# A change to a kernel

A Trainium2 kernel in raw Bass. Each change is traced through the code before it is run; then its result is given, and at the end why.

## The inputs

The reference program's inputs, by name, type and shape:

~~~text
x: float32 [16, 256, 256]
ctx_1024: float32 [16, 256, 256]
L0_xattn_igate_kernel: float32 [768, 8]
L0_xattn_igate_bias: float32 [8]
L0_xattn_fgate_kernel: float32 [768, 8]
L0_xattn_fgate_bias: float32 [8]
L0_xattn_outnorm_weight: float32 [8, 32]
L0_ffn_w12: float32 [8, 1024, 256]
L0_ffn_w3: float32 [8, 256, 512]
L0_ffn_gate_w: float32 [8, 256]
~~~

## The kernel

This version passes the check below. Parts that the changes do not touch are left out, as marked.

~~~python
from contextlib import ExitStack
import numpy as np
import concourse.bass as bass
from concourse import mybir
ALU = mybir.AluOpType
ACT = mybir.ActivationFunctionType
AX = mybir.AxisListType
F32 = mybir.dt.float32
F32R = mybir.dt.float32r
BF16 = mybir.dt.bfloat16
F16 = mybir.dt.float16
I32 = mybir.dt.int32
U32 = mybir.dt.uint32
P = 128
B, S, E = 16, 256, 256
NH, DH = 8, 32
NE, HID = 8, 512
TOPK = 2
NC = S // P
NK = E // P
HG = P // DH
NG = NH // HG
DV = DH + 1
WIDE = 3
N = B * S
NT = N // P
TILES = (N * TOPK + NE * (P - 1)) // P
LANES = TILES + TILES % 2
ROWS = N + 2 * P
ROW = E + NE
KH = HID // P
# ... lines 32 to 39 left out
HALF = P // 2
# ... lines 41 to 45 left out
PIECES = NE * NK * 2
KEPT = PIECES - B
def wait(eng, sem, value):
    if isinstance(value, int) and value <= 0:
        return
    eng.wait_ge(sem, value)
# ... lines 52 to 58 left out
def build(nc, x, ctx, ctxv, ctxT, gkq, gkk, gkv, ibias, fbias, onw, w12T, w3T, gateT, ident, lgc, rmc, trib, iota, lanes, codes, places, floors, spares, out):
# ... lines 60 to 68 left out
    table_t = table[0:N, 0:E].rearrange("(b c p) e -> b p c e", c=NC, p=P)
    with ExitStack() as stack:
        def sb(name, shape, dt=F32, on=None):
            return (on or stack).enter_context(nc.sbuf_tensor(name, shape, dt))
# ... lines 73 to 78 left out
        w12h = sb("w12h", [P, NE, NK, 2 * HID], F32R)
        w12l = sb("w12l", [P, NE, NK, 2 * HID], F32R)
# ... lines 81 to 84 left out
        scores = sb("scores", [P, NT, NE])
        etab = sb("etab", [P, TILES], I32)
        clear = sb("clear", [P, TILES], I32)
        index = sb("index", [P, TILES], U32)
# ... lines 89 to 92 left out
        wst = [sb(f"wst{i}", [P, HID], on=early) for i in range(2)]
# ... lines 94 to 99 left out
        flat_l = w12l[:].rearrange("p e k h -> p (e k h)")
        def room(flat_, at, width):
            return flat_[:, at * HID:at * HID + width].bitcast(F32)
        def kept(flat_, b):
            return flat_[:, bass.ds((b + KEPT) * HID, HID)].bitcast(F32).rearrange("p (k s) -> p k s", k=NK)
# ... lines 105 to 109 left out
        mv1 = [sb(f"mv1_{i}", [P, NC, 2], on=a) for i in range(4)]
        lnv1 = [sb(f"lnv1_{i}", [P, NC], on=a) for i in range(4)]
        rs1 = [sb(f"rs1_{i}", [P, NC], on=a) for i in range(4)]
        parts = sb("parts", [P, 2, PARTS, S], BF16, on=a)
        zrow = sb("zrow", [P, ROW], on=a)
        FREE = KEPT // 2
        X1 = [room(flat_h, FREE + i, HID).rearrange("p (c e) -> p c e", c=NC) for i in range(4)]
        Q1 = [room(flat_h, FREE + 4 + i, HID).rearrange("p (c e) -> p c e", c=NC) for i in range(2)]
        dcol = room(flat_h, FREE + 6, HID).rearrange("p (a s) -> p a s", a=4)
        zeros = room(flat_h, FREE + 7, S)
        gi, gf, fa, fm, fe, fl, lsg, cs, g, M, negM, mx = (
            room(flat_l, FREE, KEPT // 2 * HID)[:, n * S:(n + 1) * S] for n in range(12))
        rest = room(flat_l, FREE + 6, 2 * HID).rearrange("p (a q s) -> p a q s", a=2, q=PARTS - 1)
        m = ExitStack()
        KN = [sb(f"kn{i}", [P, E], on=m) for i in range(2)]
        AUG = [sb(f"aug{i}", [P, NC, NH, DV], on=m) for i in range(2)]
        VW = [sb(f"vw{i}", [P, NH, DV], on=m) for i in range(2)]
        D, C = (sb(n, [P, 2, HG * P], on=m) for n in ("d", "c"))
        X = [sb(f"x3_{i}", [P, NC, NH, DH], on=m) for i in range(2)]
        TOT = [sb(f"tot{i}", [P, NC * NH, DV], on=m) for i in range(2)]
        X2N = [sb(f"x2n{i}", [P, NC, E], on=m) for i in range(2)]
        X2T = sb("x2t", [P, NC * NK, P], on=m)
        wabs, wden, least, mu, var, z, lnz, sc = (
            sb(n, [P, NC * NH], on=m) for n in ("wabs", "wden", "least", "mu", "var", "z_", "lnz", "sc"))
        st3 = sb("st3", [P, NC, 6], on=m)
        mv3 = sb("mv3", [P, NC, 2], on=m)
        lnv3 = sb("lnv3", [P, NC], on=m)
        rs3 = sb("rs3", [P, NC], on=m)
        nb3 = sb("nb3", [P, NC], on=m)
        m.close()
# ... lines 140 to 146 stand in the diff
            return sb(name, [P, w], dt, on=r)
        m1, m2, first, ex, den2, p1, p2, zer = (
            rt(n, NT) for n in ("m1", "m2", "first", "ex", "den2", "p1", "p2", "zer"))
        ta, tb, oh1, oh2, s2, pw, cum, slotS = (
            rt(n, SCN) for n in ("ta", "tb", "oh1", "oh2", "s2", "pw", "cum", "slotS"))
        abf = rt("abf", SCN, BF16)
        slot = rt("slot", TOPK * NT)
        j16, p16 = (rt(n, TOPK * NT, BF16) for n in ("j16", "p16"))
        sloti, sj, sp_ = (rt(n, TOPK * NT, I32) for n in ("sloti", "sj", "sp_"))
        nef, base = rt("nef", NE), rt("base", NE + 1)
        nei, neb = rt("nei", NE, I32), rt("neb", NE, I32)
        OHP = [sb(f"ohp{i}", [P, P, NI], F16, on=r) for i in range(TURNS)]
        OHN = [sb(f"ohn{i}", [P, LANES, NI], F16, on=r) for i in range(TURNS)]
        SAME = [sb(f"same{i}", [P, LANES, NI], F16, on=r) for i in range(TURNS)]
        lane16, code = sb("lane16", [P, P, NI], BF16, on=r), rt("code", TOPK * NT, F16)
        place, ge, past = rt("place", 1), rt("ge", NE - 1), rt("past", 1)
        wrap = rt("wrap", TILES)
        fil, count, turns = rt("fil", TILES), rt("count", TILES), rt("turns", TILES)
        floor16, spare = rt("floor16", TILES), rt("spare", TILES)
        r.close()
        XG = [sb(f"xg{i}", [P, ROW], on=f) for i in range(NX)]
        XH = [sb(f"xh{i}", [P, NK, P], F32R, on=f) for i in range(2)]
        XL = [sb(f"xl{i}", [P, NK, P], F32R, on=f) for i in range(2)]
        SG = [sb(f"sg{i}", [P, HID], on=f) for i in range(2)]
        HD = [sb(f"hd{i}", [P, HID], on=f) for i in range(2)]
        HTH = [sb(f"hth{i}", [P, KH, P], F32R, on=f) for i in range(2)]
        HTL = [sb(f"htl{i}", [P, KH, P], F32R, on=f) for i in range(2)]
        W3H = [sb(f"w3h{i}", [P, KH * E], F32R, on=f) for i in range(2)]
        W3L = [sb(f"w3l{i}", [P, KH * E], F32R, on=f) for i in range(2)]
        MINUS = [t[:, n * HID:(n + 1) * HID] for t in W3H + W3L for n in range(2)]
        YS = [sb(f"ys{i}", [P, E], on=f) for i in range(2)]
        PC = [sb(f"pc{i}", [P, 1], on=f) for i in range(NX)]
        f.close()
        def sems(*names):
            return tuple(sem(n) for n in names)
        def two(name):
            return [sem(f"{name}_{i}") for i in range(2)]
        consts_in, zero_rows, zero_out = sems("consts_in", "zero_rows", "zero_out")
        dve_carrier, pool_carrier = sems("dve_carrier", "pool_carrier")
        gate_out = two("gate_out")
        x1_in, ct1_in = ([sem(f"{n}_{i}") for i in range(4)] for n in ("x1_in", "ct1_in"))
        ln1_steps, ln1_log, ln1_rstd, q_ready, eps_set = sems(
            "ln1_steps", "ln1_log", "ln1_rstd", "q_ready", "eps_set")
        qT_psum, qT_ready, gates_psum, gates_ready, gc_ready = sems(
            "qT_psum", "qT_ready", "gates_psum", "gates_ready", "gc_ready")
        pair_in, pair_dve, pair_act, m_parts, g_parts, g_there, g_rest, parts_out = sems(
            "pair_in", "pair_dve", "pair_act", "m_parts", "g_parts", "g_there", "g_rest", "parts_out")
        abs_ready, log_ready, g_ready, dcol_ready, cols_psum, cols_ready, fm_ready = sems(
            "abs_ready", "log_ready", "g_ready", "dcol_ready", "cols_psum", "cols_ready", "fm_ready")
        wst_in, raw_in, added = two("wst_in"), two("raw_in"), two("added")
        late_in = sems(*(f"late_in_{n}" for n in range(KEPT // 2)))
        w_hi, w_lo, dcol_zero, minus_hi, late_lo = sems("w_hi", "w_lo", "dcol_zero", "minus_hi", "late_lo")
        minus_ready = sem("minus_ready")
        in3, inv3, inx, x_out, row_out = two("in3"), two("inv3"), two("inx"), two("x_out"), two("row_out")
        zeroed, late_consts, y_done, tail_steps = sems("zeroed", "late_consts", "y_done", "tail_steps")
        e_ready, d_ready, s_ready, c_ready = sems("e_ready", "d_ready", "s_ready", "c_ready")
        vw_ready, kv_psum, kvb_ready, pv_group, inter_ready = sems(
            "vw_ready", "kv_psum", "kvb_ready", "pv_group", "inter_ready")
        o0_taken, o1_taken, post_steps, cen_ready, sq_ready = sems(
            "o0_taken", "o1_taken", "post_steps", "cen_ready", "sq_ready")
        z_ready, z_log, nb_ready, sc_ready, mix_steps, x2_ready = sems(
            "z_ready", "z_log", "nb_ready", "sc_ready", "mix_steps", "x2_ready")
# ... lines 209 to 216 stand in the diff
        y_added = two("y_added")
        xg_in = [sem(f"xg_in_{i}") for i in range(NX)]
        xt_psum, xh_ready, xl_ready, up_ready, sg_ready, hd_ready = sems(
            "xt_psum", "xh_ready", "xl_ready", "up_ready", "sg_ready", "hd_ready")
        ht_psum, hth_ready, htl_ready, y_psum, ys_ready, pc_ready = sems(
            "ht_psum", "hth_ready", "htl_ready", "y_psum", "ys_ready", "pc_ready")
        w3h_ready, w3l_ready = sems("w3h_ready", "w3l_ready")
        def mixing(eng, step):
            for b in range(4):
                step(b, b % 2)
            with eng.Fori(2, B // 2 - 1) as it:
                step(it * 2, 0)
                step(it * 2 + 1, 1)
            for b in range(B - 2, B + 3):
                step(b, b % 2)
        def has(b, back):
            return not isinstance(b, int) or 0 <= b - back < B
        def expert_tiles(eng, step):
            for j in range(NX):
                step(j, j)
            with eng.Fori(1, TILES // NX) as it:
                for x in range(NX):
                    step(it * NX + x, x)
            for x in range(NX):
                step(TILES // NX * NX + x, x)
        def stages(j):
            if not isinstance(j, int):
                return True, True, True
            return j < TILES, j + 1 < TILES, j >= 1
        N_CONST, N_LATE, N_ROWS = 4, 6, 12
        W1 = KEPT // 2
        W2 = W1 + B
# ... lines 249 to 253 left out
        def three_parts(eng, ops, src, rows_, counter, base_, lo, hi):
            for q in range(lo, hi):
                from_ = src[rows_, :] if q == 0 else rest[rows_, 0, q - 1, :]
                ops.tensor_copy(parts[rows_, 0, q, :], from_).then_inc(counter, 1)
                if q + 1 < PARTS:
                    eng.wait_ge(counter, base_ + 2 * q + 1)
                    ops.tensor_tensor(rest[rows_, 0, q, :], from_, parts[rows_, 0, q, :],
                                      ALU.subtract).then_inc(counter, 1)
# ... lines 262 to 264 left out
        def _(sp):
# ... lines 266 to 270 left out
            def later_constants():
# ... lines 272 to 277 left out
                for at in (N, N + P):
                    sp.dma_start(table[at:at + P, :], zrow[:]).then_inc(zero_out, 16)
                    sp.dma_start(out[at:at + P, :], zrow[:, 0:E]).then_inc(zero_out, 16)
# ... lines 281 to 300 left out
            def load_gates(b, i):
# ... lines 302 to 304 left out
                sp.dma_start(RM[i][0:PARTS, :, :],
                             negM_dram[:, bass.ds(b * NH, NH), :]).then_inc(in3[i], 16)
# ... lines 307 to 309 left out
            for b in range(B + 1):
# ... lines 311 to 313 left out
                if 1 <= b <= B:
                    wait(sp, gates_psum, b - 4)
                    sp.dma_start(kept(flat_l, b - 1), ctxT_t[b - 1]).then_inc(ct1_in[(b - 1) % 4], 16)
                if b == 3:
                    later_constants()
                if b == 10:
                    pair_gates(0)
                if b in (12, 13):
                    sp.wait_ge(zeroed, 1)
                    load_queries(b - 12, b - 12)
                if b in (14, 15):
                    load_values(b - 14, b - 14)
            pair_rows(0)
            sp.wait_ge(parts_out, 16 * (1 + PARTS))
            for b in range(2):
                load_gates(b, b)
            pair_gates(1)
            def step(b, i):
                o = 1 - i
                if has(b, 0) and not (isinstance(b, int) and b < 2):
                    sp.wait_ge(s_ready, 2 * NG * (b - 1))
                    load_gates(b, i)
                    load_queries(b, i)
                if has(b, 2):
                    sp.wait_ge(s_ready, 2 * NG * (b - 1))
                    sp.dma_start(kept(flat_l, b - 2).rearrange("p k s -> p (k s)"),
                                 w12T[:, bass.ds((b - 2 + KEPT) * HID, HID)]).then_inc(raw_in[i], 16)
                if has(b, 2):
                    wait(sp, x_out[i], 8 * (b - 2 - i))
                    sp.dma_start(X[i][:].rearrange("p c h d -> p c (h d)"), x_t[b - 2]).then_inc(inx[i], 16)
                if has(b, 0) and not (isinstance(b, int) and b < 2):
                    sp.wait_ge(pv_group, NC * (b - 1))
                    load_values(b, i)
                if isinstance(b, int) and b == LEAD - 2:
                    pair_rows(1)
# ... lines 349 to 393 stand in the diff
            def power(out_, log_, in_, column, counter, n, ready):
                nc.scalar.activation(log_, in_, ACT.Ln, bias=eps[:, column:column + 1]).then_inc(counter, 1)
                act.wait_ge(counter, n)
                nc.scalar.activation(out_, log_, ACT.Exp, scale=-0.5).then_inc(ready, 1)
            def high(piece, src, count, arrived):
                act.wait_ge(arrived, count)
                nc.scalar.copy(flat_h[:, bass.ds(piece * HID, HID)], src).then_inc(w_hi, 1)
            def stage1(b, x):
                i, o = x % 2, 1 - x % 2
                if has(b, 0):
                    act.wait_ge(ln1_steps, K1 * (b + 1))
                    power(rs1[x][:], lnv1[x][:], mv1[x][:, :, 1], 0, ln1_log, b + 1, ln1_rstd)
                if has(b, 1):
                    a_ = b - 1
                    act.wait_ge(qT_psum, a_ + 1)
                    nc.scalar.copy(kept(flat_h, a_).rearrange("p k s -> p (k s)"), bank[o][:]).then_inc(qT_ready, 1)
                if has(b, 2):
                    a_ = b - 2
                    act.wait_ge(gates_psum, a_ + 1)
                    wait(act, gate_out[i], 8 * (a_ - i))
                    nc.scalar.copy(GS1[i][:], bank[2 + i][0:2 * NH, 0:S]).then_inc(gates_ready, 1)
                if has(b, 3):
                    a_ = b - 3
                    act.wait_ge(gates_ready, a_ + 1)
                    act.dma_start(gate_dram[a_], GS1[o][:]).then_inc(gate_out[o], 16)
                if b % 2 and has(b, 2):
                    n = (b - 3) // 2
                    high(n, wst[n % 2][:], 16 * (n // 2 + 1), wst_in[n % 2])
            def forget(part):
                rows_ = (AHEAD, REST)[part]
# ... lines 424 to 429 left out
            def gate_parts(part, lo, hi):
                rows_ = (AHEAD, REST)[part]
                for q in range(lo, hi):
                    act.wait_ge(g_rest, PARTS * part + q + 1)
                    src = g[rows_, :] if q == 0 else rest[rows_, 1, q - 1, :]
                    nc.scalar.copy(parts[rows_, 1, q, :], src).then_inc(g_parts, 1)
# ... lines 436 to 464 left out
            def step(b, i):
                o = 1 - i
                if has(b, 1):
                    act.wait_ge(pv_group, NC * (b - 1) + 1)
                    wait(act, x2_ready, b - 2)
                    nc.scalar.copy(TOT[o][:, 0:NH, :].rearrange("p h d -> p (h d)"),
# ... lines 471 to 478 left out
                if has(b, 3):
                    act.wait_ge(x2t_psum, b - 2)
                    wait(act, score_psum, b - 3)
                    nc.scalar.copy(X2T[:].rearrange("p k s -> p (k s)"), bank[7][:]).then_inc(x2t_ready, 1)
# ... lines 483 to 486 left out
                if has(b, 1):
                    act.wait_ge(cen_ready, b)
                    wait(act, row_out[o], 8 * (b - 1 - o))
# ... lines 490 to 513 left out
                if has(b, 2):
                    act.wait_ge(inter_ready, b - 1)
                    high(b - 2 + KEPT, kept(flat_l, b - 2).rearrange("p k s -> p (k s)"), 8 * (b - 2 - i) + 16,
                         raw_in[i])
                    act.wait_ge(w_hi, W1 + b - 1)
                    act.wait_ge(w_lo, W1)
                    wait(act, added[i], 8 * (b - 2 - i))
                    nc.scalar.mul(minus[i][:], kept(flat_h, b - 2).rearrange("p k s -> p (k s)"), -1.0
                                  ).then_inc(minus_ready, 1)
                if has(b, 2):
                    act.wait_ge(x2n_ready, b - 1)
                    act.dma_start(out_t[b - 2], X[i][:].rearrange("p c h d -> p c (h d)")).then_inc(x_out[i], 16)
                    act.dma_start(table_t[b - 2], X2N[i][:]).then_inc(row_out[i], 16)
            weights(0, 0)
            for b in range(B + 3):
                step(b, b % 2)
            for n in range(KEPT // 2):
                high(KEPT // 2 + n, room(flat_l, KEPT // 2 + n, HID), 16, late_in[n])
                act.wait_ge(w_hi, W2 + n + 1)
                nc.scalar.mul(MINUS[n], room(flat_h, KEPT // 2 + n, HID), -1.0).then_inc(minus_hi, 1)
            act.wait_ge(r_diff, 1)
            nc.scalar.activation(ex[:], first[:], ACT.Exp).then_inc(r_exp, 1)
            def expert(j, x):
                i, o = x % 2, 1 - x % 2
                up, ahead, down = stages(j)
                if up:
                    act.wait_ge(up_ready, 2 * j + 1)
                    wait(act, hd_ready, j - 1)
                    nc.scalar.activation(SG[i][:], bank[2 * i][:], ACT.Silu).then_inc(sg_ready, 1)
                if down:
                    act.wait_ge(ht_psum, j)
                    wait(act, y_psum, j - 2)
                    nc.scalar.copy(HTH[o][:].rearrange("p k s -> p (k s)"), bank[5][:]).then_inc(hth_ready, 1)
                if ahead:
                    act.wait_ge(xt_psum, j + 2)
# ... lines 549 to 558 stand in the diff
                act.wait_ge(xg_in[x], (16 // NX) * (j - x) + 16)
                wait(act, ys_ready, j - NX + 1)
# ... lines 561 to 567 stand in the diff
            expert_tiles(act, expert)
        @block.vector
        def _(dve):
            v = nc.vector
            v.memset(zeros, 0.0).then_inc(pair_dve, 1)
            v.memset(eps[:, 0:1], LN_EPS)
            v.memset(eps[:, 1:2], HEAD_EPS).then_inc(eps_set, 1)
            v.memset(zrow[:], 0.0).then_inc(zero_rows, 1)
            v.memset(dcol, 0.0).then_inc(dcol_zero, 1)
            dve.wait_ge(consts_in, 16 * N_CONST)
            v.tensor_tensor(gc[:], gk[:], gv[:], ALU.add).then_inc(gc_ready, 1)
            def statistics(counter, b, rows_, st_, mv_):
                for c in range(NC):
                    v.bn_stats(st_[:, c, :], rows_[:, c]).then_inc(counter, 1)
                dve.wait_ge(counter, K1 * b + NC)
                dve.sem_inc(dve_carrier, 1)
                for c in range(NC):
                    v.bn_aggr(mv_[:, c, :], st_[:, c, :]).then_inc(counter, 1)
            def stage1(b, x):
                if has(b, 0):
                    dve.wait_ge(x1_in[x], 4 * (b - x) + 16)
                    statistics(ln1_steps, b, X1[x], st1[x], mv1[x])
                if has(b, 1):
                    a_, y, o = b - 1, (x - 1) % 4, 1 - x % 2
                    dve.wait_ge(ln1_rstd, a_ + 1)
                    wait(dve, qT_psum, a_ - 1)
                    for c in range(NC):
                        ins = v.tensor_scalar(Q1[o][:, c, :], X1[y][:, c, :], mv1[y][:, c, 0:1],
                                              rs1[y][:, c:c + 1], ALU.subtract, ALU.mult)
                    ins.then_inc(q_ready, 1)
            K2 = 5
            def preactivation(part):
# ... lines 600 to 608 left out
                st.then(v.tensor_tensor(lsg[rows_, :], fm[rows_, :], fl[rows_, :], ALU.subtract))
                st.then(v.tensor_tensor_scan(cs[rows_, :], lsg[rows_, :], zeros[rows_, :], 0.0, ALU.add, ALU.add))
                st.then(v.scalar_tensor_tensor(g[rows_, :], gi[rows_, :], ib[rows_, 0:1], cs[rows_, :],
                                               ALU.add, ALU.subtract))
                dve.sem_inc(g_there, 1)
# ... lines 614 to 621 left out
            def columns(part, from_):
# ... lines 623 to 625 left out
                at = from_[:].rearrange("p (a q) -> p a q", a=4)[:, :, rows_]
                v.tensor_copy(cols[:, 0:2, lo:hi], at[:, 0:2])
                v.tensor_scalar(cols[:, 2:4, lo:hi], at[:, 2:4], NORM_EPS, LARGEST,
# ... lines 629 to 641 left out
            routing = Steps(dve, r_steps, 0)
            EARLY = NC * (B - 1)
            def te(t):
                return t[:].rearrange("p (t e) -> p t e", e=NE)
            def top2(lo, hi):
                cut = slice(lo, hi)
                io_e = io[:, 0:NE].unsqueeze(1).broadcast_to([P, hi - lo, NE])
                def over_e(t):
                    return t[:, cut].unsqueeze(2).broadcast_to([P, hi - lo, NE])
                def argmax(src, best, onehot):
                    routing.then(v.tensor_reduce(best[:, cut], src, AX.X, ALU.max))
                    routing.then(v.tensor_tensor(te(ta)[:, cut], src, over_e(best), ALU.is_equal))
                    routing.then(v.scalar_tensor_tensor(te(tb)[:, cut], te(ta)[:, cut], float(-NE), io_e,
# ... lines 655 to 664 left out
            def step(b, i):
# ... lines 666 to 670 left out
                def combine(c):
                    for r_ in range(2):
# ... lines 673 to 675 left out
                        wait(dve, pv_group, b * NC + c)
# ... lines 677 to 689 left out
                if post:
                    dve.wait_ge(inter_ready, b)
                    dve.wait_ge(pv_group, NC * b)
                    wait(dve, x2_ready, pb - 1)
                    fac = cols[:, 1, bass.ds(pb * NH, NH)].unsqueeze(2).broadcast_to([P, NH, DV])
# ... lines 695 to 703 left out
                if post:
# ... lines 705 to 709 left out
                    v.scalar_tensor_tensor(wden[:].rearrange("p (c h) -> p c h", c=NC),
                                           wabs[:].rearrange("p (c h) -> p c h", c=NC), NORM_EPS,
                                           cols[:, 2:4, bass.ds(pb * NH, NH)], ALU.add, ALU.max)
                    st.then(v.scalar_tensor_tensor(vals, heads(mu), -1.0 / DH, vals, ALU.mult, ALU.add))
                    dve.sem_inc(cen_ready, 1)
# ... lines 715 to 733 left out
                if isinstance(b, int) and b == B + 2:
                    dve.wait_ge(score_ready, B - 1)
                    dve.wait_ge(inter_ready, B)
                    top2(0, EARLY)
                if has(b, 3):
                    dve.wait_ge(score_psum, b - 2)
                    v.tensor_copy(scores[:, bass.ds((b - 3) * NC, NC), :],
                                  bank[6][:, NH * DV:NH * DV + NC * NE].rearrange("p (c e) -> p c e", c=NC)
                                  ).then_inc(score_ready, 1)
            mixing(dve, step)
            st = routing
            def over_all(t):
                return t[:].unsqueeze(2).broadcast_to([P, NT, NE])
            def probabilities():
                v.tensor_tensor(first[:], m2[:], m1[:], ALU.subtract).then_inc(r_diff, 1)
                dve.wait_ge(r_exp, 1)
                st.then(v.tensor_scalar(den2[:], ex[:], 1.0, None, ALU.add))
                st.then(v.reciprocal(p1[:], den2[:]))
                st.then(v.tensor_tensor(p2[:], ex[:], p1[:], ALU.mult))
                st.then(v.tensor_tensor(te(ta), te(oh1), over_all(p1), ALU.mult))
                st.then(v.tensor_tensor(te(tb), te(oh2), over_all(p2), ALU.mult))
                v.tensor_tensor(pw[:], ta[:], tb[:], ALU.add).then_inc(probs_ready, 1)
            def tile_experts():
                st.then(v.tensor_scalar(ge[:], base[:, 1:NE], place[:, 0:1], None, ALU.is_le))
                v.tensor_reduce(past[:], ge[:], AX.X, ALU.add).then_inc(past_ready, 1)
            def tile_turns():
                dve.wait_ge(past_psum, 1)
                st.then(v.tensor_copy(count[0:1, :], bank[3][0:1, 0:TILES]))
                st.then(v.tensor_copy(etab[0:1, :], count[0:1, :]))
                st.then(v.tensor_tensor(turns[0:1, 1:], count[0:1, 1:], count[0:1, 0:TILES - 1], ALU.not_equal))
                st.then(v.memset(clear[0:1, 0:1], 16))
                dve.wait_ge(slot_consts, 32)
                v.scalar_tensor_tensor(clear[0:1, 1:], turns[0:1, 1:], 16.0, floor16[0:1, 1:],
# ... lines 767 to 775 stand in the diff
            rank = bank[0][:, 0:SCN]
            tot = bank[0][:, SCN:2 * SCN]
            for e in range(NE):
                ins = v.tensor_tensor_scan(te(cum)[:, :, e], tot.rearrange("p (t e) -> p t e", e=NE)[:, :, e], zer[:],
                                           0.0, ALU.add, ALU.add)
            st.then(ins)
            st.then(v.tensor_scalar(nei[:], te(cum)[:, NT - 1, :], float(P - 1), None, ALU.add))
            st.then(v.tensor_scalar(neb[:], nei[:], 7, None, ALU.arith_shift_right))
            st.then(v.tensor_copy(nef[:], neb[:]))
            st.then(v.memset(base[:, 0:1], 0.0))
            st.then(v.tensor_tensor_scan(base[:, 1:], nef[:], zer[:, 0:NE], 0.0, ALU.add, ALU.add))
            st.then(v.tensor_tensor(slotS[:], cum[:], tot, ALU.subtract))
            st.then(v.tensor_tensor(slotS[:], slotS[:], rank, ALU.add))
            st.then(v.scalar_tensor_tensor(te(slotS), base[:, 0:NE].unsqueeze(1).broadcast_to([P, NT, NE]), float(P),
                                           te(slotS), ALU.mult, ALU.add))
            for k, oh in enumerate((oh1, oh2)):
                st.then(v.tensor_tensor(ta[:], oh[:], slotS[:], ALU.mult))
                st.then(v.tensor_reduce(slot[:].rearrange("p (t k) -> p t k", k=TOPK)[:, :, k], te(ta), AX.X, ALU.add))
            st.then(v.tensor_copy(sloti[:], slot[:]))
            v.tensor_scalar(sj[:], sloti[:], 7, None, ALU.arith_shift_right)
            st.then(v.tensor_scalar(sp_[:], sloti[:], P - 1, None, ALU.bitwise_and))
            v.tensor_copy(j16[:], sj[:])
            st.then(v.tensor_copy(p16[:], sp_[:]))
            def hots(m):
                i, cut = m % TURNS, slice(m * NI, (m + 1) * NI)
                def over(t, n):
                    return t[:, cut].unsqueeze(1).broadcast_to([P, n, NI])
                wait(dve, inverted, m - TURNS + 1)
                v.tensor_tensor(SAME[i][:], lane16[:, 0:LANES, :], over(j16, LANES), ALU.is_equal).then_inc(same_ready, 1)
                v.tensor_tensor(OHP[i][:], lane16[:], over(p16, P), ALU.is_equal)
                dve.wait_ge(same_ready, m + 1)
# ... lines 807 to 814 left out
            dve.wait_ge(inverted, TOPK * NT // NI)
            token = bank[1][:, 0:TILES]
            st.then(v.scalar_tensor_tensor(fil[:], token, 0.0, spare[:], ALU.is_equal, ALU.mult))
            st.then(v.tensor_scalar(wrap[:], token, 0.0, float(N + 1), ALU.is_lt, ALU.mult))
            st.then(v.scalar_tensor_tensor(count[:], token, -1.0, wrap[:], ALU.add, ALU.add))
            v.tensor_tensor(index[:], count[:], fil[:], ALU.add).then_inc(tables, 1)
            def low(j, i):
                dve.wait_ge(xh_ready, j + 1)
                wait(dve, up_ready, 2 * (j - 1))
                v.tensor_tensor(XL[i][:].rearrange("p k s -> p (k s)"), bank[4][:, 0:E],
                                XH[i][:].bitcast(F32).rearrange("p k s -> p (k s)"),
                                ALU.subtract).then_inc(xl_ready, 1)
            def expert(j, x):
                i, o = x % 2, 1 - x % 2
                up, ahead, down = stages(j)
                if down:
                    dve.wait_ge(hth_ready, j)
                    wait(dve, y_psum, j - 2)
                    v.tensor_tensor(HTL[o][:].rearrange("p k s -> p (k s)"), bank[5][:],
                                    HTH[o][:].bitcast(F32).rearrange("p k s -> p (k s)"),
                                    ALU.subtract).then_inc(htl_ready, 1)
                if up:
                    dve.wait_ge(sg_ready, j + 1)
                    dve.wait_ge(up_ready, 2 * (j + 1))
                    wait(dve, ht_psum, j - 1)
                    v.tensor_tensor(HD[i][:], SG[i][:], bank[2 * i + 1][:], ALU.mult).then_inc(hd_ready, 1)
                if ahead:
                    low(j + 1, 1 - i)
                if down:
                    dve.wait_ge(y_psum, j)
                    dve.wait_ge(pc_ready, j)
# ... lines 846 to 858 stand in the diff
        def _(pool):
            q = nc.gpsimd
            def low(piece, src, count):
                pool.wait_ge(w_hi, count)
                at = bass.ds(piece * HID, HID)
                q.tensor_tensor(flat_l[:, at], src, flat_h[:, at].bitcast(F32), ALU.subtract).then_inc(w_lo, 1)
            def load_w(piece, i, count):
                wait(pool, w_lo, count)
                pool.sem_inc(pool_carrier, 1)
                q.dma_start(wst[i][:], w12T[:, bass.ds(piece * HID, HID)]).then_inc(wst_in[i], 16)
            def gate_rests(part):
                rows_ = (AHEAD, REST)[part]
                pool.wait_ge(g_there, part + 1)
                pool.sem_inc(g_rest, 1)
                for k in range(PARTS - 1):
                    pool.wait_ge(g_parts, PARTS * part + k + 1)
                    src = g[rows_, :] if k == 0 else rest[rows_, 1, k - 1, :]
                    q.tensor_tensor(rest[rows_, 1, k, :], src, parts[rows_, 1, k, :], ALU.subtract).then_inc(g_rest, 1)
            def mask_constants(i):
                for lo, hi in ((0, PARTS), (GROWS, MROWS - 1), (MROWS - 1, MROWS)):
                    q.dma_start(LG[i][lo:hi, :, :], lgc[lo:hi, :].rearrange("q (a s) -> q a s", a=2)
                                ).then_inc(mask_rows, 16)
                for lo, hi in ((PARTS, GROWS), (GROWS, MROWS - 1), (MROWS - 1, MROWS)):
                    q.dma_start(RM[i][lo:hi, :, :], rmc[lo:hi, :].rearrange("q (h s) -> q h s", h=NH)
                                ).then_inc(mask_rows, 16)
            for i in range(2):
                q.memset(QBD[i][:], 0.0)
                ins = q.memset(KVB[i][:], 0.0)
            ins.then_inc(zeroed, 1)
            for b in range(B + 2):
                if b % 2:
                    n = (b - 1) // 2
                    if n < W1:
# ... lines 892 to 896 left out
                if b == 12:
                    pool.wait_ge(w_lo, 5)
# ... lines 899 to 901 left out
            def weighted(b, i):
                pool.wait_ge(inv3[i], loaded(b, i, LOADSV))
                wait(pool, kv_psum, b - 1)
                q.tensor_tensor(VW[i][:], AUG[i][:, 0],
                                cols[:, 0, bass.ds(b * NH, NH)].unsqueeze(2).broadcast_to([P, NH, DV]),
                                ALU.mult).then_inc(vw_ready, 1)
            def step(b, i):
                pb, o = b - 2, 1 - i
                if has(b, 2) and not (isinstance(b, int) and b == B + 1):
# ... lines 911 to 915 left out
                    for c in range(NC):
                        pool.wait_ge(mix_steps, 2 * NC * pb + c + 1)
                        if c == NC - 1:
                            pool.sem_inc(y_done, 1)
# ... lines 920 to 925 left out
                if has(b, 3):
                    pool.wait_ge(minus_ready, b - 2)
                    q.dma_start(flat_l[:, bass.ds((b - 3 + KEPT) * HID, HID)], minus[o][:],
                                accum_op=ALU.add).then_inc(added[o], 16)
# ... lines 930 to 938 left out
            for n in range(KEPT // 2):
                pool.wait_ge(minus_hi, n + 1)
                q.dma_start(flat_l[:, (W1 + n) * HID:(W1 + n + 1) * HID], MINUS[n].bitcast(F32), accum_op=ALU.add).then_inc(late_lo, 16)
            def gather(j):
# ... lines 943 to 945 left out
                q.indirect_dma_start(out=XG[x][:], out_offset=None, in_=table,
                                     in_offset=bass.IndirectOffsetOnAxis(ap=index[:, j:j + 1], axis=0)
                                     ).then_inc(xg_in[x], 16)
            def add(j):
                o = j % 2
                pool.wait_ge(ys_ready, j + 1)
                pool.wait_ge(may_add, j + 1)
                q.indirect_dma_start(out=out, out_offset=bass.IndirectOffsetOnAxis(ap=index[:, j:j + 1], axis=0),
                                     in_=YS[o][:], in_offset=None, compute_op=ALU.add).then_inc(y_added[o], 16)
            pool.wait_ge(tables, 1)
            pool.wait_ge(probs_out, 16)
            for i in range(2):
                pool.wait_ge(x_out[i], 16 * (B // 2))
                pool.wait_ge(row_out[i], 16 * (B // 2))
# ... lines 960 to 962 left out
            for j in range(TILES + 1):
                if j + NX - 1 < TILES:
# ... lines 965 to 967 left out
            for o in range(2):
                pool.wait_ge(y_added[o], 16 * ((TILES + 1 - o) // 2))
        @block.tensor
        def _(pe):
# ... lines 972 to 982 left out
            def gates(b, x):
# ... lines 984 to 990 left out
                for k in range(NK):
                    ins = mm(o, gc[:, k, :], kept(flat_l, b)[:, k, :], start=False, stop=(k == NK - 1))
# ... lines 993 to 1010 left out
            def exponents(b, i, c):
                if c == 0:
                    pe.wait_ge(in3[i], loaded(b, i, LOADS3))
                for r_ in range(2):
                    k = (b * NC + c) * 2 + r_
                    wait(pe, d_ready, k - 1)
                    for a_ in range(2):
                        at = c * P + a_ * HALF
                        ins = mm(weighs[:, r_, :].rearrange("p (n j q) -> p n j q", n=NG, j=2)[
                                     :, :, :, a_ * HALF:(a_ + 1) * HALF],
                                 LG[i][:, a_, c * P:(c + 1) * P],
                                 RM[i][:].rearrange("p (n j) s -> p n j s", n=NG)[:, :, r_ * 2:(r_ + 1) * 2, at:at + HALF],
                                 start=True, stop=True)
                    ins.then_inc(e_ready, 1)
            def scores_(b, i, c):
                wait(pe, c_ready, (b * NC + c) * 2)
                for hg in range(NG):
                    for r_ in range(2):
                        rows_ = slice(r_ * 2 * DH, (r_ + 1) * 2 * DH)
                        ins = mm(dots[:, r_, hg * 2 * P:(hg + 1) * 2 * P], kept(flat_l, b)[rows_, hg, c * P:(c + 1) * P],
# ... lines 1031 to 1033 left out
            def values(b, i, c):
# ... lines 1035 to 1040 left out
                for h in range(NH):
                    hg, j = h // HG, h % HG
                    wide = min(WIDE, (NC - c) * NH - h) * DV
                    at = (c * NH + h) * DV
                    from_ = (hg * 2 + j % 2) * P
                    ins = mm(bank[4 + c][:, h * DV:h * DV + wide], C[:, j // 2, from_:from_ + P],
                             AUG[i][:].rearrange("p c h d -> p (c h d)")[:, at:at + wide], start=True, stop=True)
                ins.then_inc(pv_group, 1)
            def step(b, i):
                main, late, o = has(b, 0), has(b, 3), 1 - i
                if main:
                    scores_(b, i, 0)
                    pe.wait_ge(vw_ready, b + 1)
                    wait(pe, score_ready, b - 3)
# ... lines 1055 to 1083 left out
                if late:
                    pe.wait_ge(x2t_ready, b - 2)
                    wait(pe, score_ready, b - 3)
                    pe.wait_ge(kvb_ready, min(HG * (b + 1), HG * B) if isinstance(b, int) else HG * (b + 1))
                    for c in range(NC):
                        at = NH * DV + c * NE
                        for k in range(NK):
                            ins = mm(bank[6][:, at:at + WIDE * DV], X2T[:, c * NK + k, :], gate_w[:, k, :],
# ... lines 1092 to 1102 left out
            pe.wait_ge(r_ones, 1)
            mm(bank[0][:, 0:SCN], tri[:, 0, :], abf[:], start=True, stop=True)
            mm(bank[0][:, SCN:2 * SCN], tri[:, 1, :], abf[:], start=True, stop=True).then_inc(r_counts, 1)
# ... lines 1106 to 1121 left out
            def expert(j, x):
                i, o = x % 2, 1 - x % 2
                up, ahead, down = stages(j)
                def half_up(half):
                    acc = bank[2 * i + half][:]
                    for k in range(NK):
                        wh = w12h[:, bass.ds(e, 1), k, half * HID:(half + 1) * HID].rearrange("p a h -> p (a h)")
                        wl = w12l[:, bass.ds(e, 1), k, half * HID:(half + 1) * HID].rearrange("p a h -> p (a h)")
# ... lines 1130 to 1133 left out
                if up:
                    e = pe.value_load(etab[0:1, bass.ds(j, 1)], min_val=0, max_val=NE - 1)
# ... lines 1136 to 1138 left out
                if down:
                    pe.wait_ge(hd_ready, j)
                    wait(pe, htl_ready, j - 1)
                    for k in range(KH):
# ... lines 1143 to 1148 left out
                if down:
                    acc = bank[6][:, 0:E]
                    pe.wait_ge(hth_ready, j)
                    pe.wait_ge(w3l_ready, j)
                    wait(pe, ys_ready, j - 1)
                    for k in range(KH):
                        mm(acc, HTH[o][:, k, :], W3L[o][:, k * E:(k + 1) * E], start=(k == 0), stop=False)
                        mm(acc, HTH[o][:, k, :], W3H[o][:, k * E:(k + 1) * E], start=False, stop=False)
                    pe.wait_ge(htl_ready, j)
                    for k in range(KH):
                        ins = mm(acc, HTL[o][:, k, :], W3H[o][:, k * E:(k + 1) * E], start=False, stop=(k == KH - 1))
                    ins.then_inc(y_psum, 1)
            pe.wait_ge(tables, 1)
            pe.wait_ge(w_lo, W1)
            for i in range(2):
                pe.wait_ge(added[i], 16 * (B // 2))
            pe.wait_ge(late_lo, 16 * (KEPT // 2))
            rows(0, 0)
            expert_tiles(pe, expert)
_OUT = (ROWS, E)
def kernel(x, ctx_1024, L0_xattn_igate_kernel, L0_xattn_igate_bias, L0_xattn_fgate_kernel,
# ... lines 1170 to 1174 left out
    a = {k: np.asarray(v) for k, v in dict(
        x=x, ctx=ctx_1024, ik=L0_xattn_igate_kernel, ib=L0_xattn_igate_bias, fk=L0_xattn_fgate_kernel,
        fb=L0_xattn_fgate_bias, onw=L0_xattn_outnorm_weight, w12=L0_ffn_w12, w3=L0_ffn_w3,
        gate=L0_ffn_gate_w).items()}
    ctx2 = a["ctx"].reshape(N, E)
# ... lines 1180 to 1189 left out
    ins = {
        "x": a["x"].reshape(N, E),
# ... lines 1192 to 1197 left out
        "onw": np.broadcast_to(a["onw"].reshape(1, E), (P, E)),
        "w12T": a["w12"].transpose(2, 0, 1).reshape(NK, P, NE, 2 * HID).transpose(1, 2, 0, 3).reshape(P, -1),
        "w3T": a["w3"].transpose(2, 0, 1).reshape(KH, P, NE, E).transpose(1, 2, 0, 3).reshape(P, -1),
        "gateT": np.concatenate([a["gate"].T.reshape(NK, P, NE).transpose(1, 0, 2),
                                 np.zeros((P, NK, WIDE * DV - NE), np.float32)], axis=2).reshape(P, -1),
# ... lines 1203 to 1210 left out
        "floors": np.broadcast_to(16 * np.maximum((np.arange(TILES) - 1) // 2, 0), (P, TILES)).astype(np.float32),
        "spares": (N + 1 + P * (np.arange(TILES) % 2)[None, :] + p).astype(np.float32),
# ... lines 1213 to 1221 left out
    return r.results[0]["out_rows"][0:N].reshape(B, S, E)
~~~

## The check

Each version is built for the chip and then run in the instruction-level simulator with its race detector on. The run must end, and the outputs must be finite and agree with the reference within bounds. A version can fail by a data race, a semaphore race, a deadlock, NaN or inf, wrong values, a read of memory that it has not written, or a refusal by the build. The simulator fills memory that was never written with NaN and refuses most reads of bytes that still belong to an earlier tile.

## Change 1, to the kernel above

~~~diff
--- before.py
+++ after.py
@@ -140,7 +140,7 @@
         a.close()
         early.close()
         f = ExitStack()
-        w3 = sb("w3", [P, NE, KH, E], on=f)
+        W3 = [sb(f"w3_{i}", [P, KH * E], on=f) for i in range(2)]
         r = ExitStack()
         SCN = NT * NE
         def rt(name, w, dt=F32):
@@ -209,8 +209,9 @@
         late_steps, var3_log, rstd3, x2n_ready = sems("late_steps", "var3_log", "rstd3", "x2n_ready")
         x2t_psum, x2t_ready, score_psum, score_ready = sems(
             "x2t_psum", "x2t_ready", "score_psum", "score_ready")
-        w3_in, r_steps, r_diff, r_exp, r_ones, r_counts, probs_ready, probs_out = sems(
-            "w3_in", "r_steps", "r_diff", "r_exp", "r_ones", "r_counts", "probs_ready", "probs_out")
+        w3_in = two("w3_in")
+        r_steps, r_diff, r_exp, r_ones, r_counts, probs_ready, probs_out = sems(
+            "r_steps", "r_diff", "r_exp", "r_ones", "r_counts", "probs_ready", "probs_out")
         hots_ready, inverted, tables, codes_in = sems("hots_ready", "inverted", "tables", "codes_in")
         same_ready, past_ready, past_psum = sems("same_ready", "past_ready", "past_psum")
         clear_ready, may_add, slot_consts, mask_rows = sems("clear_ready", "may_add", "slot_consts", "mask_rows")
@@ -349,45 +350,52 @@
                 if isinstance(b, int) and b == LEAD - 1:
                     sp.wait_ge(parts_out, 32 * (1 + PARTS))
                     sp.wait_ge(zero_out, 64)
+            def load_late(n):
+                at = (KEPT // 2 + n) * HID
+                sp.dma_start(room(flat_l, KEPT // 2 + n, HID), w12T[:, at:at + HID]).then_inc(late_in[n], 16)
             for b in range(B + 3):
                 step(b, b % 2)
-            for i in range(2):
-                sp.wait_ge(x_out[i], 16 * (B // 2))
-                sp.wait_ge(row_out[i], 16 * (B // 2))
-            sp.wait_ge(score_ready, B)
+                if b in (B, B + 1):
+                    for n in range(4 * (b - B), 4 * (b - B) + 4):
+                        load_late(n)
+            sp.wait_ge(pv_group, NC * B)
             sp.dma_start(lane16[:], lanes.rearrange("p (q m) -> p q m", m=NI)).then_inc(codes_in, 16)
             sp.dma_start(code[:], codes).then_inc(codes_in, 16)
             sp.dma_start(place[:], places).then_inc(codes_in, 16)
             sp.dma_start(floor16[:], floors).then_inc(slot_consts, 16)
             sp.dma_start(spare[:], spares).then_inc(slot_consts, 16)
-            for n in range(KEPT // 2):
-                at = (KEPT // 2 + n) * HID
-                sp.dma_start(room(flat_l, KEPT // 2 + n, HID), w12T[:, at:at + HID]).then_inc(late_in[n], 16)
-            sp.wait_ge(w_lo, W1)
-            for i in range(2):
-                sp.wait_ge(added[i], 16 * (B // 2))
-            for e in range(NE):
-                sp.dma_start(w3[:, e], w3T[:, e * KH * E:(e + 1) * KH * E].rearrange(
-                    "p (k d) -> p k d", k=KH)).then_inc(w3_in, 16)
             sp.wait_ge(probs_ready, 1)
             sp.dma_start(table[0:N, E:ROW].rearrange("(t p) e -> p t e", p=P),
                          pw[:].rearrange("p (t e) -> p t e", e=NE)).then_inc(probs_out, 16)
-            sp.wait_ge(w3_in, 16 * NE)
-            sp.wait_ge(probs_out, 16)
+            def load_w3(j, i):
+                wait(sp, w3l_ready, j - 1)
+                e = sp.value_load(etab[0:1, bass.ds(j, 1)], min_val=0, max_val=NE - 1)
+                sp.dma_start(W3[i][:], w3T[:, bass.ds(e * (KH * E), KH * E)]).then_inc(w3_in[i], 16)
             def order(j, o):
                 at = sp.value_load(clear[0:1, bass.ds(j, 1)], min_val=16, max_val=16 * TILES)
                 sp.wait_ge(y_added[1 - o], at)
                 sp.sem_inc(may_add, 1)
             sp.wait_ge(clear_ready, 1)
-            sp.sem_inc(may_add, 1)
-            for j in range(1, 3):
-                sp.wait_ge(y_added[1 - j % 2], 16)
-                sp.sem_inc(may_add, 1)
-            order(3, 1)
-            with sp.Fori(2, TILES // 2) as it:
+            for i in range(2):
+                sp.wait_ge(added[i], 16 * (B // 2))
+            load_w3(0, 0)
+            load_w3(1, 1)
+            for j in range(4):
+                load_w3(j + 2, j % 2)
+                if j == 0:
+                    sp.sem_inc(may_add, 1)
+                elif j < 3:
+                    sp.wait_ge(y_added[1 - j % 2], 16)
+                    sp.sem_inc(may_add, 1)
+                else:
+                    order(j, 1)
+            with sp.Fori(2, (TILES - 2) // 2) as it:
                 for o in range(2):
+                    load_w3(it * 2 + o + 2, o)
                     order(it * 2 + o, o)
-            for j in range(TILES // 2 * 2, TILES):
+            for j in range((TILES - 2) // 2 * 2, TILES):
+                if j + 2 < TILES:
+                    load_w3(j + 2, j % 2)
                 order(j, j % 2)
         @block.scalar
         def _(act):
@@ -549,10 +557,9 @@
                     wait(act, up_ready, 2 * j)
                     nc.scalar.copy(XH[o][:].rearrange("p k s -> p (k s)"), bank[4][:, 0:E]).then_inc(xh_ready, 1)
                 if up:
-                    e = act.value_load(etab[0:1, bass.ds(j, 1)], min_val=0, max_val=NE - 1)
+                    act.wait_ge(w3_in[i], 8 * (j - i) + 16)
                     wait(act, y_psum, j - 1)
-                    nc.scalar.copy(W3H[i][:], w3[:, bass.ds(e, 1)].rearrange("p a k d -> p (a k d)")
-                                   ).then_inc(w3h_ready, 1)
+                    nc.scalar.copy(W3H[i][:], W3[i][:]).then_inc(w3h_ready, 1)
                 if ahead:
                     weigh(j + 1, (x + 1) % NX)
             def weigh(j, x):
@@ -561,7 +568,6 @@
                 e = act.value_load(etab[0:1, bass.ds(j, 1)], min_val=0, max_val=NE - 1)
                 nc.scalar.copy(PC[x][:], XG[x][:, bass.ds(e + E, 1)]).then_inc(pc_ready, 1)
             act.wait_ge(tables, 1)
-            act.wait_ge(w3_in, 16 * NE)
             act.wait_ge(xt_psum, 1)
             nc.scalar.copy(XH[0][:].rearrange("p k s -> p (k s)"), bank[4][:, 0:E]).then_inc(xh_ready, 1)
             weigh(0, 0)
@@ -767,9 +773,6 @@
                                        ALU.mult, ALU.add).then_inc(clear_ready, 1)
             v.memset(zer[:], 0.0)
             dve.wait_ge(score_ready, B)
-            for i in range(2):
-                dve.wait_ge(x_out[i], 16 * (B // 2))
-                dve.wait_ge(row_out[i], 16 * (B // 2))
             top2(EARLY, NT)
             v.tensor_tensor(abf[:], oh1[:], oh2[:], ALU.add).then_inc(r_ones, 1)
             dve.wait_ge(r_counts, 1)
@@ -846,13 +849,10 @@
                     wait(dve, y_added[o], 8 * (j - 1 - o))
                     v.tensor_scalar(YS[o][:], bank[6][:, 0:E], PC[(x - 1) % NX][:, 0:1], None, ALU.mult).then_inc(ys_ready, 1)
                 if up:
-                    e = dve.value_load(etab[0:1, bass.ds(j, 1)], min_val=0, max_val=NE - 1)
                     dve.wait_ge(w3h_ready, j + 1)
                     wait(dve, y_psum, j - 1)
-                    v.tensor_tensor(W3L[i][:], w3[:, bass.ds(e, 1)].rearrange("p a k d -> p (a k d)"),
-                                    W3H[i][:].bitcast(F32), ALU.subtract).then_inc(w3l_ready, 1)
+                    v.tensor_tensor(W3L[i][:], W3[i][:], W3H[i][:].bitcast(F32), ALU.subtract).then_inc(w3l_ready, 1)
             low(0, 0)
-            dve.wait_ge(w3_in, 16 * NE)
             dve.wait_ge(tables, 1)
             expert_tiles(dve, expert)
         @block.gpsimd
~~~

### Trace

1. The hunks in order.
 - `w3` [P, 8, 4, 256] (32768 bytes per partition) becomes `W3`, two tiles of [P, 1024] (8192 bytes). Everything on `r` and `f` after it moves down 24576 bytes.
 - `w3_in` becomes a pair.
 - SP: `load_late` moves to trips b = 16 and 17. The waits on `x_out`, `row_out` and `score_ready` give way to `pv_group` 32. The waits on `w_lo`, `w3_in` and `probs_out` go. `load_w3` joins the `order` loop.
 - ACT: `W3H[i]` is copied from `W3[i]` after `w3_in[i]`; the initial `w3_in` wait goes.
 - DVE: four output waits before `top2(EARLY, NT)` go. `W3L[i]` reads `W3[i]`, and the initial `w3_in` wait goes.

2. Loop coverage of `load_w3`. TILES = (8192 + 1016) // 128 = 71. Tiles 0 and 1 load first, then the range(4) block loads 2 to 5. `Fori(2, 34)` covers j = 4 to 67 and loads 6 to 69. The tail starts at 34 * 2 = 68, loads tile 70, and skips 71 and 72. `order` runs for 3, 4 to 67, and 68 to 70; tiles 0, 1 and 2 get the increments by hand. All 71 tiles are loaded once and all 71 `may_add` increments exist.

3. Slot reuse. Load j into `W3[j % 2]` waits for `w3l_ready` j - 1, so tile j - 2's `W3L` is done. That subtract itself waited for `w3h_ready` j - 1, so ACT's read is done too. ACT waits for `8 * (j - i) + 16`: j = 0 gives 16, j = 1 gives 16, j = 2 gives 32, j = 70 gives 576 = 36 loads of 16. The next load on the same semaphore starts only after the earlier one was consumed, so no two in flight share a count. DVE reads `W3[i]` after `w3h_ready`, which inherits the DMA's arrival.

4. Can SP's `load_w3(j + 2)` starve `order(j)`? It needs `w3l_ready` j + 1, which DVE posts at the end of expert(j). Before it, DVE needs `y_psum` j and `y_added` for tile j - 3. The weights for tile j - 1 were loaded in SP's trip j - 3, and `may_add` for tile j - 3 was also given there. For j = 3: `load_w3(5)` needs tile 3's split, whose `YS` reuse needs tile 0's add, granted at j = 0. For j = 68 the same holds with tile 65. No cycle.

5. Operands of the new load. `etab` is written before `clear_ready` in `tile_turns`, in a chain of `st.then`, and SP waits for `clear_ready` 1. The source slice is e * 1024, width 1024; e = 7 ends at 8192, the width of `w3T`. Source and target are both fp32, legal for an SP DMA.

6. `W3` lies at the bottom of the reused region, over early buffers such as `wst`. Is Pool's `low` still reading `wst`? The `w_lo` wait is gone, yet SP waits for both `added[i]` at 128. Those follow `minus_ready`, and ACT waited for `w_lo`, W1 before each `minus`. The order is inherited.

7. Late raw pieces at b = 16, 17 land in `flat_l` pieces 8 to 15, where the gate rows and `rest` lived. SP has by then passed `s_ready` 2 * NG * 15 in that step, far beyond the `parts_out` wait at LEAD - 1. The value of LEAD is in left-out lines, but `b == LEAD - 1` sits in the same SP program, and PE's batch 14 consumes the rest columns. Nothing printed reads these pieces later. ACT's `high` still waits for `late_in[n]` 16.

8. `late_in` used to be issued after `x_out` and `row_out`, so ACT's writes of `MINUS` inherited those completions. They no longer do. ACT starts the last `X` and `X2N` DMAs at b = 17 and never waits for them. Does `MINUS` overlap those buffers? Inside `m`, `X` is at 16576 to 20672 and `X2N` at 24896 to 28992. With NX = 4, `W3H` and `W3L` begin 24704 after the `W3` tiles, so now about 32896 to 49280 from the base, formerly 57472 to 73856. Let M be the start of `m`.

9. M depends on left-out allocations, but the passing code bounds it. Its `top2(0, EARLY)` at b = 18 wrote tiles from 32768 to about 38900 without an output wait. For that to be clean, `X2N` demands M above about 14000 (M below 3900 is excluded by `wst`, `parts` and `zrow`), and `X` then demands M above about 22300. The space between 22300 and 32700 would put `X` under the new `MINUS`. `LG`, `RM` (8192 bytes each, two of them), `QBD` and `KVB` are absent from the printed `m` list. If they are on `early`, M is about 40000, `X` starts above 56000, and the new `MINUS` is clear. The wait for `inter_ready` B ahead of that `top2` fits such a placement.

10. DVE's removed waits and SP's removed waits concern `r`. It now starts at 8192, and its fixed small tiles take about 11 KiB. The one-hot tiles must end before `MINUS` as in the passing code, since those writes were unordered with `hots` and the relative offsets are unchanged. So `r` ends below about 32900, while the bound of step 9 puts `X` above about 38900. The removed output waits guard nothing there.

11. SP's DMA into `lane16` now follows `pv_group` 32 only. PE has then finished the last exponents and values. Whether `QBD` is under `lane16` and still read by a later inter-chunk matmul sits in left-out lines; nothing printed shows it.

12. `XH`, `XL` over `pw`: Pool gathers after `probs_out` 16 and after all `x_out` and `row_out`; ACT's first `XH` follows `xt_psum`, which follows the gather. PE waits for `late_lo` before `rows(0, 0)`, so ACT's first `W3H` write also follows the DMAs that read `MINUS`. `YS`, moved to about 49280, is written behind the same gather.

13. Weighing: the weight stream is sound in counts, slots and progress. The riskiest new access is ACT's `MINUS` write, no longer behind `x_out` and `row_out`; it is closed by placement under the layout that the passing `top2` favours, not by a semaphore. A data race is the residual risk, there or at `lane16`. The forecast is a pass.

Verdict before the run: it passes the check (chance of passing: 70 in 100).

### Result

The version passed the check. It also gave the right result on a Trainium2 chip.

## Why change 1 passed

A near version failed with a data race:

~~~text
RaceCondition: Single-core race (core 0)
WRITE(w3_0) without proper synchronization with prior op READ(wst0) that updates added_0 to 128, but this WRITE only waited on added_0 >= 112. Both are SDMA packets (numbered per (queue, engine) ring, over the whole run, in the order their producers registered them): prior is packets on SWDGE queue 0 (qPoolDynamic) engines 0,1,2,3,4,5,6,7,8,9,10,11,12,13,14,15 (#34 on engine 0); current is packets on HWDGE queue of SP (qSPDynamicHW) engines 0,1,2,3,4,5,6,7,8,9,10,11,12,13,14,15 (#248 on engine 0): different DMA queues, and nothing but a waited semaphore orders packets across queues. Remedy: wa [cut]
[cut]
~~~

From that version to this one:

~~~diff
--- before.py
+++ after.py
@@ -351,10 +351,13 @@
                     sp.wait_ge(parts_out, 32 * (1 + PARTS))
                     sp.wait_ge(zero_out, 64)
+            def load_late(n):
+                at = (KEPT // 2 + n) * HID
+                sp.dma_start(room(flat_l, KEPT // 2 + n, HID), w12T[:, at:at + HID]).then_inc(late_in[n], 16)
             for b in range(B + 3):
                 step(b, b % 2)
-            for i in range(2):
-                sp.wait_ge(x_out[i], 16 * (B // 2))
-                sp.wait_ge(row_out[i], 16 * (B // 2))
-            sp.wait_ge(score_ready, B)
+                if b in (B, B + 1):
+                    for n in range(4 * (b - B), 4 * (b - B) + 4):
+                        load_late(n)
+            sp.wait_ge(pv_group, NC * B)
             sp.dma_start(lane16[:], lanes.rearrange("p (q m) -> p q m", m=NI)).then_inc(codes_in, 16)
             sp.dma_start(code[:], codes).then_inc(codes_in, 16)
@@ -362,7 +365,4 @@
             sp.dma_start(floor16[:], floors).then_inc(slot_consts, 16)
             sp.dma_start(spare[:], spares).then_inc(slot_consts, 16)
-            for n in range(KEPT // 2):
-                at = (KEPT // 2 + n) * HID
-                sp.dma_start(room(flat_l, KEPT // 2 + n, HID), w12T[:, at:at + HID]).then_inc(late_in[n], 16)
             sp.wait_ge(probs_ready, 1)
             sp.dma_start(table[0:N, E:ROW].rearrange("(t p) e -> p t e", p=P),
@@ -377,4 +377,6 @@
                 sp.sem_inc(may_add, 1)
             sp.wait_ge(clear_ready, 1)
+            for i in range(2):
+                sp.wait_ge(added[i], 16 * (B // 2))
             load_w3(0, 0)
             load_w3(1, 1)
@@ -772,7 +774,4 @@
             v.memset(zer[:], 0.0)
             dve.wait_ge(score_ready, B)
-            for i in range(2):
-                dve.wait_ge(x_out[i], 16 * (B // 2))
-                dve.wait_ge(row_out[i], 16 * (B // 2))
             top2(EARLY, NT)
             v.tensor_tensor(abf[:], oh1[:], oh2[:], ALU.add).then_inc(r_ones, 1)
~~~

The weak point is the first weight load into `W3`. `W3` takes the lowest bytes, among them those that `wst` held before `early` closed. Pool's accumulating DMAs (`in_=minus[o][:]`, `.then_inc(added[o], 16)`) read those bytes: the message names a read of `wst0` that updates `added_0`, and those DMAs are the only printed ones that increment `added`. The definition of `minus` is left out.

The line `sp.wait_ge(added[i], 16 * (B // 2))` stands before `load_w3(0, 0)` and demands 128 on both semaphores. It covers all eight accumulates per slot.

The near version lacked it there. Its message names the write to `w3_0` against the read that brings `added_0` to 128, with only 112 waited on. That 112 matches ACT's `wait(act, added[i], 8 * (b - 2 - i))` at b = 16, i = 0, likely inherited by SP. The last even accumulate is issued at b = 17.

Waits on `x_out` and `row_out` in the near version order other DMAs. In the kernel before the change, `added` waits also stood before the `w3` loads.

The rule comes from the message and from the DMA skill page: DMAs on different queues have no order of their own; a waited completion semaphore at its full count orders them.

The trace in hindsight. The forecast was right. Step 6 decided it: it placed `W3` over `wst` and cited both `added` waits at 128. It asked only about Pool's `low`; the reader that the near version's run exposes is the accumulating DMA.

Step 13 ranks the risk without support in "The riskiest new access is ACT's `MINUS` write": the only one that a run demonstrated is SP's DMA into `w3_0`, closed by `added` 128, not by placement.

Steps 8 to 10 rest on NX = 4 and on unprinted allocations; "M is about 40000" is a guess. Step 9's "8192 bytes each" does not hold for `LG`: its printed uses reach 2 * 256 elements, 2048 bytes at fp32, and the dtype of `RM` is not printed. Step 11 rests on left-out lines. The result settles the doubts about `MINUS` and `lane16` for this build only. The loop counts recount: 71 tiles, `w3_in[0]` ending at 576.

To carry over. When a DMA-filled buffer is laid over one that an accumulating DMA reads, check that the issuing engine waits for that DMA's last completion count before the first overwrite, not just an earlier count inherited through another engine.
